# A change to a kernel

A Trainium2 kernel in raw Bass. Each change is traced through the code before it is run; then its result is given, and at the end why.

## The inputs

From the reference program:

~~~python
kernel_name = 'mk_xattn_ffn_d2_seqx_r8_496b78'
~~~

The reference program's inputs, by name, type and shape:

~~~text
x: float32 [64, 64, 256]
ctx_2048: float32 [64, 64, 256]
mask_BxS2_ik0: int32 [64, 64]
L0_xattn_W_q: float32 [64, 512]
L0_xattn_W_kv: float32 [64, 1024]
L0_xattn_W_out: float32 [512, 64]
L0_xattn_b_out: float32 [64]
L0_ffn_gate_w: float32 [16, 256]
L0_ffn_w1: float32 [16, 64, 256]
L0_ffn_w2: float32 [16, 256, 64]
L0_ffn_w3: float32 [16, 64, 256]
L0_ffn_ws_gate: float32 [256, 256]
L0_ffn_ws_up: float32 [256, 256]
L0_ffn_ws_down: float32 [256, 256]
L0_ffn_shared_gate_w: float32 [1, 256]
L1_xattn_Wq: float32 [256, 256]
L1_xattn_bq: float32 [256]
L1_xattn_Wk: float32 [256, 256]
L1_xattn_bk: float32 [256]
L1_xattn_Wv: float32 [256, 256]
L1_xattn_bv: float32 [256]
L1_xattn_Wo: float32 [256, 256]
L1_xattn_bo: float32 [256]
L1_xattn_ln_gamma: float32 [256]
L1_xattn_ln_beta: float32 [256]
L1_xattn_residual_scale: float32 []
L1_ffn_gate_w: float32 [32, 256]
L1_ffn_gate_b: float32 [32]
L1_ffn_w_gate: float32 [32, 256, 128]
L1_ffn_b_gate: float32 [32, 128]
L1_ffn_w_up: float32 [32, 256, 128]
L1_ffn_b_up: float32 [32, 128]
L1_ffn_w_down: float32 [32, 128, 256]
L1_ffn_b_down: float32 [32, 256]
~~~

## The kernel

This version passes the check below. Parts that the changes do not touch are left out, as marked.

~~~python
import concourse.bass as bass
from concourse import mybir
from contextlib import ExitStack
F32 = mybir.dt.float32
BF16 = mybir.dt.bfloat16
I32 = mybir.dt.int32
ALU = mybir.AluOpType
ACT = mybir.ActivationFunctionType
AX = mybir.AxisListType
P = 128
B, S, H = 64, 64, 256
T = B * S
NT = T // P
KT = H // P
EPS = 1e-5
A_HEADS = 8
A_DH = 64
A_N = H
# ... lines 19 to 28 left out
    def sbuf(self, name, shape, dt=F32):
        return self.ctx.enter_context(self.nc.sbuf_tensor(f"{self.name}_{name}", shape, dt))
    def psum(self, name, shape, dt=F32):
        return self.ctx.enter_context(self.nc.psum_tensor(f"{self.name}_{name}", shape, dt))
    def sem(self, name):
        semaphore = self.nc.alloc_semaphore(f"{self.name}_{name}")
        self.semaphores.append(semaphore)
        return semaphore
# ... lines 37 to 55 left out
    def sbuf(self, name, shape, dt=F32):
        if dt != F32:
            return self.stages.ctx.enter_context(self.nc.sbuf_tensor(f"{self.name}_{name}", shape, dt))
        words = 1
        for n in shape[1:]:
            words *= n
        first = self.used[0]
        self.used[0] += words
        view = self.arena[0:shape[0], first:first + words]
        if len(shape) == 2:
            return view
        dims = dict(zip("abcdef", shape[1:]))
        return view.rearrange(f"p ({' '.join(dims)}) -> p {' '.join(dims)}", **dims)
    def bank(self, first, count=1):
        return self.stages.banks[:, first, :] if count == 1 else self.stages.banks[:, first:first + count, :]
    def sem(self, name):
        semaphore = self.nc.alloc_semaphore(f"{self.name}_{name}")
        self.stages.semaphores.append(semaphore)
        return semaphore
def setup_attention_weights(ph, block, nc, ins, sb):
# ... lines 76 to 85 left out
    def _(sp):
        for c in range(2):
            sp.dma_start(wq[:, :, c, :], ins["wq"]).then_inc(weights_in, 16)
            sp.dma_start(wv[:, :, c, :], ins["wv"]).then_inc(weights_in, 16)
            sp.dma_start(sb["b_out"][c * S:(c + 1) * S, :], ins["b_out"]).then_inc(weights_in, 16)
        sp.dma_start(wk[:, :, :], ins["wk"]).then_inc(weights_in, 16)
        sp.dma_start(wo[:, :, :], ins["wo"]).then_inc(weights_in, 16)
    @block.gpsimd
    def _(pool):
# ... lines 95 to 98 left out
        pool.affine_select(out=sb["ident"][:, :], in_=sb["ident"][:, :], compare_op=ALU.not_equal, fill=1.0,
                           base=0, pattern=[[-1, P]], channel_multiplier=1).then_inc(zeroed, 1)
# ... lines 101 to 109 left out
        last.then_inc(folded, 1)
    @block.vector
    def _(dve):
        dve.wait_ge(folded, 1)
        nc.vector.tensor_scalar(sb["a_dup"][:, :], ps[:, 0, :], float(A_DH) ** -0.5, None, ALU.mult).then_inc(copied, 1)
        nc.vector.tensor_copy(sb["b_dup"][:, :], ps[:, 1, :]).then_inc(copied, 1)
        dve.wait_ge(copied, 2)
        dve.wait_ge(weights_in, 16 * 8)
def attention0(nc, ins, sb, scratch, later=(), later_written=None):
    TILE = 4
    TOTAL = NT * TILE
    BODY = 2 * TILE
    with ExitStack() as ctx:
# ... lines 123 to 130 stand in the diff
        shift = ph.sbuf("shift", [P, 1])
        q_sb = ph.sbuf("q_sb", [P, 2, 2, A_N])
        vb = ph.sbuf("vb", [P, 2, KT, 2, A_HEADS * S])
        prob = scratch[:, 0:16, :].rearrange("p (s c) n -> p s c n", s=4)
        prob_t = scratch[:, 16:32, :].rearrange("p (i b k x) (y n) -> p i b k (x y) n", i=2, b=2, k=2, n=P)
        negmax = ph.sbuf("negmax", [P, 2, 4])
        sums = ph.sbuf("sums", [P, 2, 4])
        rsum = ph.sbuf("rsum", [P, 2, 4])
        ps_s = ph.psum("ps_s", [P, 2, 4, A_N])
# ... lines 140 to 146 stand in the diff
        s_made, max_ready, exp_ready = ph.sem("s_made"), ph.sem("max_ready"), ph.sem("exp_ready")
        rsum_ready, prob_ready = ph.sem("rsum_ready"), ph.sem("prob_ready")
        t_made, t_ready = ph.sem("t_made"), ph.sem("t_ready")
        o_made, x_ready = ph.sem("o_made"), ph.sem("x_ready")
        passed = ph.sem("passed")
        block = ctx.enter_context(nc.Block())
        def done(eng, s, it, per, index):
            if isinstance(it, int):
                if it * per + index >= 0:
                    eng.wait_ge(s, it * per + index + 1)
            else:
                eng.wait_ge(s, it * per + (index + 1))
        def pair_done(eng, s, it, p):
            done(eng, s, it, BODY, p)
        def step_done(eng, s, it, n):
            done(eng, s, it, 2 * BODY, n)
# ... lines 163 to 173 stand in the diff
            def load(it, t):
                tile = it * 2 + t
                for c in range(2):
# ... lines 177 to 191 stand in the diff
                t, c = p // TILE, p % TILE
                kt, part = c % KT, c // KT
                if c == 0:
                    tile_done(pe, xn_ready, it, t)
                    tile_loaded(pe, it, t)
                pair_done(pe, v_ready, it, p - 1)
                pair_done(pe, x_ready, it, p - 4)
                for b in range(2):
                    half = slice(b * S, (b + 1) * S)
                    nc.tensor.matmul(ps_qo[:, b, A_N:2 * A_N], a_dup[half, c * P:(c + 1) * P],
                                     xn[half, t % 2, :], start=True, stop=True)
                for b in range(2):
                    half = slice(b * S, (b + 1) * S)
                    last = nc.tensor.matmul(ps_qo[:, b, 0:A_N], ctx_d[half, t % 2, b, kt * P:(kt + 1) * P],
                                            b_dup[half, part * A_N:(part + 1) * A_N], start=True, stop=True)
                last.then_inc(qv_made, 1)
            def scores(it, n):
                p, b = n // 2, n % 2
                pair_done(pe, q_ready, it, p)
                step_done(pe, exp_ready, it, n - 2)
                for qt in range(2):
                    for h in range(2):
                        half = slice(h * S, (h + 1) * S)
                        last = nc.tensor.matmul(ps_s[:, b, 2 * h + qt, :], q_sb[half, p % 2, b, qt * P:(qt + 1) * P],
                                                ctx_d[half, p // TILE % 2, b, :], start=True, stop=True)
                last.then_inc(s_made, 1)
            def transposes(it, n):
                step_done(pe, prob_ready, it, n)
                step_done(pe, t_ready, it, n - 1)
                pe.sem_inc(passed, 1)
# ... lines 222 to 228 left out
            def outputs(it, p):
                step_done(pe, t_ready, it, 2 * p + 1)
                if exists(it, p + 3):
                    pair_done(pe, v_ready, it, p + 3)
                else:
                    pair_done(pe, x_ready, it, p - 1)
                for h in range(2):
                    head = p % TILE * 2 + h
                    for kt in range(KT):
                        for b in range(2):
                            last = nc.tensor.matmul(ps_qo[b * S:(b + 1) * S, 0, 0:A_N],
                                                    vb[:, p // TILE % 2, kt, b, head * S:(head + 1) * S],
# ... lines 241 to 243 left out
            def period(it, r):
                if exists(it, r + 1):
                    scores(it, 2 * r + 2)
                if exists(it, r + 2):
                    queries_values(it, r + 2)
                if exists(it, r + 1):
                    scores(it, 2 * r + 3)
                if exists(it, r):
                    transposes(it, 2 * r)
                if exists(it, r - 1):
                    outputs(it, r - 1)
                if exists(it, r):
                    transposes(it, 2 * r + 1)
            run(pe, period)
        @block.scalar
        def _(act):
            def copy_queries(it, p):
                pair_done(act, qv_made, it, p)
                step_done(act, s_made, it, 2 * p - 3)
                nc.scalar.activation(q_sb[:, p % 2, :, :], ps_qo[:, :, A_N:2 * A_N], ACT.Copy).then_inc(q_ready, 1)
            def copy_values(it, v):
                t, c = v // TILE, v % TILE
                kt, part = c % KT, c // KT
                pair_done(act, qv_made, it, v)
# ... lines 268 to 273 stand in the diff
                pair_done(act, qv_made, it, t * TILE - 5)
                nc.scalar.activation(xn[:, t % 2, :], tile, ACT.Identity, bias=shift[:, 0:1], scale=rstd[:, 0:1])\
                    .then_inc(xn_ready, 1)
            def exps(it, n):
                step_done(act, max_ready, it, n)
                step_done(act, t_made, it, n - 4)
                step_done(act, rsum_ready, it, n - 2)
                for c in range(4):
                    last = nc.scalar.activation(prob[:, n % 4, c, :], ps_s[:, n % 2, c, :], ACT.Exp,
                                                bias=negmax[:, n % 2, c:c + 1], accum_out=sums[:, n % 2, c:c + 1])
                last.then_inc(exp_ready, 1)
            def period(it, r):
                if exists(it, r + 2):
                    copy_queries(it, r + 2)
                    copy_values(it, r + 2)
                if r % TILE == 1 and exists(it, r + TILE - 1):
                    norm_apply(it, r // TILE + 1)
# ... lines 291 to 310 stand in the diff
                                        negate=True).then_inc(max_ready, 1)
            def reciprocals(it, n):
                step_done(dve, exp_ready, it, n)
                step_done(dve, prob_ready, it, n - 2)
                nc.vector.reciprocal(rsum[:, n % 2, :], sums[:, n % 2, :]).then_inc(rsum_ready, 1)
            def copy_transposed(it, n):
                step_done(dve, t_made, it, n)
                pair_done(dve, o_made, it, n // 2 - 2)
                nc.vector.tensor_copy(prob_t[:, n // 2 % 2, n % 2, :, :, :].rearrange("p k c (d s) -> p d (k c) s", d=2),
                                      ps_t[:, :, :, :].rearrange("p d k (c s) -> p d (k c) s", s=S)).then_inc(t_ready, 1)
            def residual(it, p):
                tile = x_sb[:, bass.ds(it * 2 + p // TILE, 1), :].rearrange("p a n -> p (a n)")
                pair_done(dve, o_made, it, p)
                pair_done(dve, x_ready, it, p - 1)
                if p % TILE == TILE - 1:
                    nc.vector.scalar_tensor_tensor(out=tile, in0=ps_qo[:, 0, 0:A_N], scalar=sb["b_out"][:, 0:1], in1=tile,
                                                   op0=ALU.add, op1=ALU.add).then_inc(x_ready, 1)
                else:
                    nc.vector.tensor_tensor(tile, ps_qo[:, 0, 0:A_N], tile, ALU.add).then_inc(x_ready, 1)
            def period(it, r):
                if exists(it, r + 1):
                    maxima(it, 2 * r + 2)
                    maxima(it, 2 * r + 3)
                if exists(it, r):
                    copy_transposed(it, 2 * r)
                if exists(it, r + 1):
                    reciprocals(it, 2 * r + 2)
                if exists(it, r - 1):
                    residual(it, r - 1)
                if exists(it, r):
# ... lines 341 to 348 stand in the diff
        def _(pool):
            def normalise(it, n):
                step_done(pool, rsum_ready, it, n)
# ... lines 352 to 368 stand in the diff
                if exists(it, r + 1):
                    normalise(it, 2 * r + 3)
            run(pool, period)
GT = 4
NG = NT // GT
GN = GT * P
RW = H + 16
DEST, WEIGHT = H, H + 1
DUMP = T * GT
class Moe:
    def __init__(self, nc, name, experts, top, inner):
        self.name, self.E, self.K, self.I = name, experts, top, inner
        self.CAP = T + P
        self.NB = (T * top + experts * (P - 1)) // P + 1
# ... lines 383 to 388 left out
    def tables(self, ctx, nc):
# ... lines 390 to 394 left out
        self.chosen = sbt("_chosen", [P, NT, K], F32)
        self.iota = sbt("_iota", [P, GT * K, E], F32)
        self.region = sbt("_region", [P, GT, E], F32)
        self.total = sbt("_total", [P, E], BF16)
# ... lines 399 to 410 left out
def setup_constants(ph, block, nc, ins, sb, moes, zeroed):
# ... lines 412 to 415 left out
    def _(pool):
# ... lines 417 to 420 left out
        nc.gpsimd.iota(sb["block_iota"][:, :], pattern=[[1, 256]], base=0, channel_multiplier=0,
                       allow_small_or_imprecise_dtypes=True).then_inc(made, 1)
        pool.wait_ge(made, 5)
        nc.gpsimd.affine_select(out=sb["before"][:, :], in_=sb["before"][:, :], compare_op=ALU.is_gt, fill=0.0,
                                base=0, pattern=[[1, P]], channel_multiplier=-1).then_inc(made, 1)
        nc.gpsimd.affine_select(out=sb["upto"][:, :], in_=sb["upto"][:, :], compare_op=ALU.is_ge, fill=0.0,
                                base=0, pattern=[[1, P]], channel_multiplier=-1).then_inc(made, 1)
        for m in moes:
            nc.gpsimd.iota(m.iota[:, :, :], pattern=[[0, GT * m.K], [1, m.E]], base=0, channel_multiplier=0,
                           allow_small_or_imprecise_dtypes=True).then_inc(made, 1)
            nc.gpsimd.iota(m.region[:, :, :], pattern=[[0, GT], [m.CAP, m.E]], base=0, channel_multiplier=0,
                           allow_small_or_imprecise_dtypes=True).then_inc(made, 1)
            nc.gpsimd.iota(m.place[:, :, :, :], pattern=[[GT * P * m.K, NG], [1, m.K], [P * m.K, GT]], base=0,
                           channel_multiplier=m.K).then_inc(made, 1)
            nc.gpsimd.memset(m.total[:, :], 0.0).then_inc(made, 1)
        nc.gpsimd.iota(sb["zeros"][:, DEST:DEST + 1].bitcast(I32), pattern=[[0, 1]], base=DUMP,
# ... lines 437 to 439 left out
    def _(dve):
        dve.wait_ge(bias_in, 32)
        nc.vector.tensor_scalar(sb["bias1"][:, 1, :], sb["bias1"][:, 1, :], 1.0, None, ALU.add).then_inc(bias_raised, 1)
        dve.wait_ge(bias_raised, 1)
    @block.sync
    def _(sp):
        sp.dma_start(sb["bias1"][:, :, :], ins["bias_gu1"].rearrange("e (u n) -> e u n", u=2)).then_inc(bias_in, 16)
        sp.wait_ge(zeroed, 1)
        sp.dma_start(sb["b_down"][0:m1.E, :], ins["b_down1"]).then_inc(bias_in, 16)
class Tables:
    def __init__(self, ph, m, bias):
        E, NB = m.E, m.NB
        self.bias = bias
# ... lines 453 to 464 left out
class Entered:
    def __init__(self, m, tb, later_written, later_count):
        self.m, self.tb, self.later_written, self.later_count = m, tb, later_written, later_count
    def tables(self, eng):
        eng.wait_ge(self.tb.dve_done, 9 if self.tb.bias is None else 12)
    def __call__(self, pool):
        self.tables(pool)
        if self.tb.bias is not None:
# ... lines 473 to 476 left out
def block_tables(block, nc, sb, m, tb, ps, counts_final):
# ... lines 478 to 481 left out
    def _(pe):
        counts_final(pe)
        nc.tensor.matmul(ps[0][0:E, 0:1], m.total[:, :], sb["ones"][:, 0:1], start=True, stop=True)
        nc.tensor.matmul(ps[1][0:1, 0:E], sb["ones"][:, 0:1], m.total[:, :], start=True, stop=True).then_inc(pe_done, 1)
# ... lines 486 to 490 left out
        if tb.bias is not None:
            pe.wait_ge(dve_done, 12)
            for u in range(2):
                last = nc.tensor.matmul(ps[0][0:m.I, u * 256:u * 256 + NB], tb.bias[:, u, :], tb.of_block[:, :], start=True, stop=True)
            last.then_inc(tb.bias_made, 1)
    def pad(eng, engine_type, half):
        eng.wait_ge(tables_ready, 1)
        with eng.Fori(0, E // 8) as n:
            _, at = nc.values_load_multi_w_load_instructions(
                m.pad_row[0:1, bass.ds(n * 8 + 4 * half, 4)], (engine_type,), min_val=0, max_val=(E - 1) * m.CAP + T,
                skip_runtime_bounds_check_because="an expert has at most one row of each token")
            for row in at:
                eng.dma_start(m.rows_in[bass.ds(row, P), :], sb["zeros"][:, :]).then_inc(padded[half], 16)
# ... lines 504 to 507 left out
    def _(dve):
        dve.wait_ge(pe_done, 1)
        nc.vector.tensor_scalar(count[:, 0:1], ps[0][0:E, 0:1], float(P - 1), None, ALU.add).then_inc(dve_done, 1)
        nc.vector.tensor_tensor(m.pad_row[:, :], ps[1][0:1, 0:E], m.region[0:1, 0, :], ALU.add).then_inc(tables_ready, 1)
# ... lines 512 to 523 left out
        nc.vector.tensor_scalar(row[:, 0, :], ps[3][0:1, 0:NB], float(m.CAP), None, ALU.mult).then_inc(dve_done, 1)
        nc.vector.tensor_tensor(row[:, 1, :], sb["block_iota"][0:1, 0:NB], ps[3][0:1, 256:256 + NB], ALU.subtract).then_inc(dve_done, 1)
        dve.wait_ge(dve_done, 8)
        nc.vector.scalar_tensor_tensor(out=m.block_row[:, :], in0=row[:, 1, :], scalar=float(P), in1=row[:, 0, :],
                                       op0=ALU.mult, op1=ALU.add).then_inc(dve_done, 1)
        dve.wait_ge(dve_done, 9)
        if tb.bias is not None:
# ... lines 531 to 545 left out
def experts(stages, block, nc, sb, m, w_gu, w_down, bias, entered):
    NB, I = m.NB, m.I
    HALVES = P // I
    BODY, RING = 8, 4
    ph = Stage(stages, f"{m.name}_experts")
# ... lines 551 to 562 left out
    passed = ph.sem("passed")
    rows_loaded = [ph.sem(f"rows_loaded{n}") for n in range(BODY)]
# ... lines 565 to 568 left out
    gu_used = a_ready if bias is None else ph.sem("gu_used")
# ... lines 570 to 572 left out
    def done(eng, s, it, r):
        eng.wait_ge(s, it * BODY + (r + 1 + LD))
    def exists(it, r):
        return not isinstance(it, int) or 0 <= it * BODY + r < NP
    def run(eng, step):
# ... lines 578 to 583 left out
    def block_experts(engine_type):
        loaded = {}
        def of_pair(it, r):
            first = r // 2 * 2
            if (str(it), first) not in loaded:
                _, loaded[str(it), first] = nc.values_load_multi_w_load_instructions(
                    m.block_expert[0:1, bass.ds(it * (2 * BODY) + 2 * first, 4)], (engine_type,), min_val=0,
                    max_val=m.E - 1, skip_runtime_bounds_check_because="block_tables bounds it by the last expert")
            return loaded[str(it), first][2 * (r - first):2 * (r - first) + 2]
        return of_pair
    @block.sync
    def _(sp):
        top = m.E * m.CAP + (m.spare - 1) * P
        entered.tables(sp)
        def load(r):
# ... lines 599 to 606 left out
            for b in range(2):
                sp.dma_start(rows[:, r % BODY, b, :], m.rows_in[bass.ds(at[b], P), :]).then_inc(rows_loaded[r % BODY], 16)
# ... lines 609 to 611 left out
    def _(pe):
        pe.wait_ge(opened, 1)
        experts_of = block_experts(mybir.EngineType.PE)
        def transposes(it, q):
            pe.wait_ge(rows_loaded[q % BODY], it * 32 + 32 * (q // BODY + 1))
# ... lines 617 to 622 left out
        def gate_up(it, q):
# ... lines 624 to 626 left out
            pe.sem_inc(passed, 1)
# ... lines 628 to 633 left out
        def down(it, q):
# ... lines 635 to 637 left out
            pe.sem_inc(passed, 1)
            for b in range(2):
                weights = w_down[:, b, bass.ds(e[b], 1), :] if HALVES == 2 else w_down[:, bass.ds(e[b], 1), :]
# ... lines 641 to 643 left out
        def step(it, r):
            if exists(it, r + 2):
                transposes(it, r + 2)
            if exists(it, r + 1):
                gate_up(it, r + 1)
            if exists(it, r - 1):
# ... lines 650 to 652 left out
    def _(act):
        act.wait_ge(opened, 1)
        experts_of = block_experts(mybir.EngineType.Activation)
        def step(it, r):
            if exists(it, r + 2):
# ... lines 658 to 661 left out
            if exists(it, r + 2):
                e = experts_of(it, r + 2)
                for b in range(2):
                    last = nc.scalar.activation(w_now[:, r % 2, b, :, :].rearrange("p k n -> p (k n)"),
                                                w_gu[:, bass.ds(e[b], 1), :, :].rearrange("p a k n -> p (a k n)"), ACT.Copy)
                last.then_inc(w_ready, 1)
            if exists(it, r + 1):
                q = r + 1
                if bias is None:
# ... lines 671 to 680 left out
    def _(dve):
        dve.wait_ge(opened, 1)
        def clip(n):
            done(dve, gu_made, 0, n)
            done(dve, a_ready, 0, n - 2)
            for b in range(2):
                last = nc.vector.tensor_scalar(gate[:, n % 2, b, :], ps_gu[:, n % 2, 0, b, :],
                                               bias[:, 0, 2 * n + b:2 * n + b + 1], LIMIT, ALU.add, ALU.min)
            last.then_inc(gate_ready, 1)
            for b in range(2):
                last = nc.vector.tensor_scalar(up[:, n % 2, b, :], ps_gu[:, n % 2, 1, b, :],
                                               bias[:, 1, 2 * n + b:2 * n + b + 1], LIMIT + 1.0, ALU.add, ALU.min)
            last.then_inc(gu_used, 1)
        def product(n):
            done(dve, function_ready, 0, n)
            done(dve, y_made, 0, n - RING)
            if bias is None:
                for b in range(2):
                    last = nc.vector.tensor_tensor(act_t[half(b), n % RING, 0, :], glu[I:P, n % 2, b, :],
                                                   ps_gu[I:P, n % 2, 0, b, :], ALU.mult)
                last.then_inc(a_ready, 1)
            else:
                nc.vector.tensor_tensor(gate[:, n % 2, :, :], gate[:, n % 2, :, :], glu[:, n % 2, :, :], ALU.mult)\
                    .then_inc(glu_ready, 1)
                dve.wait_ge(glu_ready, n + 1)
                nc.vector.scalar_tensor_tensor(out=act_t[:, n % RING, :, :], in0=up[:, n % 2, :, :], scalar=1.0 - LIMIT,
                                               in1=gate[:, n % 2, :, :], op0=ALU.max, op1=ALU.mult).then_inc(a_ready, 1)
        def weigh(n):
# ... lines 709 to 711 left out
            for b in range(2):
                last = nc.vector.tensor_scalar(outs[:, n % RING, b, :], ps_y[:, n % 2, b, 0:H],
                                               rows[:, n % BODY, b, WEIGHT:WEIGHT + 1], None, ALU.mult)
# ... lines 715 to 723 left out
    def _(pool):
        for s in dict.fromkeys((x_made, x_ready, w_ready, gu_made, gate_ready, gu_used, function_ready, a_ready, y_made, y_ready)):
            pool.sem_inc(s, LD)
        entered(pool)
        pool.sem_inc(opened, 1)
        def store(it, r):
            done(pool, y_ready, it, r)
            pool.sem_inc(passed, 1)
# ... lines 732 to 738 left out
    def all_stored(eng):
        for n in range(RING):
            eng.wait_ge(rows_stored[n], 32 * (NP // RING))
    return all_stored
class Routing:
    def __init__(self, ph, nc, sb, m, wg, bias):
        ph = ph.part(f"{m.name}_routing")
        E, K = m.E, m.K
        self.nc, self.sb, self.m, self.wg, self.bias = nc, sb, m, wg, bias
# ... lines 748 to 787 left out
    def choose(self, dve, it, q, done):
# ... lines 789 to 793 left out
        else:
            nc.vector.tensor_tensor(self.logits[:, :, :], ps, self.bias[:, :].unsqueeze(1).to_broadcast([P, GT, E]),
                                    ALU.add).then_inc(self.logits_ready, 1)
        done(dve, self.logits_ready, it, q)
        dve.sem_inc(self.passed, 1)
# ... lines 799 to 802 left out
        dve.sem_inc(self.passed, 1)
# ... lines 804 to 827 left out
    def weigh(self, dve, it, q, done):
        nc, m = self.nc, self.m
        done(dve, self.powers_ready, it, q)
        nc.vector.tensor_reduce(self.share[:, 0, :], self.powers[:, :, :], AX.X, ALU.add).then_inc(self.weigh_steps, 1)
        dve.wait_ge(self.weigh_steps, it * 4 + (2 * q + 1))
        dve.sem_inc(self.passed, 1)
        nc.vector.reciprocal(self.share[:, 1, :], self.share[:, 0, :]).then_inc(self.weigh_steps, 1)
        dve.wait_ge(self.weigh_steps, it * 4 + (2 * q + 2))
        dve.sem_inc(self.passed, 1)
# ... lines 837 to 844 left out
            nc.tensor.matmul(out, sb["before"][:, :], self.mask[:, j, :], start=True, stop=False)
# ... lines 846 to 849 left out
    def place_rows(self, dve, it, q, done):
        nc, m, K, E = self.nc, self.m, self.m.K, self.m.E
        done(dve, self.ranks_made, it, q)
        nc.vector.tensor_tensor(self.place[:, :, :], self.ps[:, 0:GT * E].rearrange("p (j e) -> p j e", j=GT),
                                m.region[:, :, :], ALU.add).then_inc(self.place_ready, 1)
# ... lines 855 to 867 left out
        nc.vector.tensor_reduce(self.slots_f[:, :], self.picked[:, :, :], AX.X, ALU.add).then_inc(self.steps, 1)
        self.step_done(dve, it, q, 8)
        nc.vector.tensor_copy(self.slots[:, (it * 2 + q) % self.RING, :], self.slots_f[:, :]).then_inc(self.slots_ready, 1)
    def scatter(self, pool, it, q, xn, k, turn, done):
# ... lines 872 to 880 left out
        nc.gpsimd.tensor_copy(xn[:, :, WEIGHT], m.weight[:, it * 2 + q, k, :]).then_inc(self.tails_set, 1)
        pool.wait_ge(self.tails_set, turn + 1)
        for j in range(GT):
            n = j * m.K + k
            pool.indirect_dma_start(m.rows_in, bass.IndirectOffsetOnAxis(ap=self.slots[:, slot, n:n + 1], axis=0),
                                    xn[:, j, :], None).then_inc(self.scattered[slot], 16)
    def clear_tails(self, pool, xn):
        self.nc.gpsimd.memset(xn[:, :, :, H + 2:RW], 0.0).then_inc(self.tails_cleared, 1)
        pool.wait_ge(self.tails_cleared, 1)
    def mark_sent(self, pool, it, q):
# ... lines 891 to 893 left out
        pool.sem_inc(self.rows_sent, 1)
    def start(self, pool, lead):
        for s in (self.logits_made, self.logits_ready, self.mask_ready, self.ranks_made, self.place_ready,
                  self.slots_ready, self.behind_ready, self.weights_ready, self.powers_ready):
            pool.sem_inc(s, lead)
        pool.sem_inc(self.rows_sent, lead)
def shared_expert(stages, block, nc, sb, m, w, later, later_written, written_before):
    ph = Stage(stages, "shared")
    DEPTH = 4
    x_sb = sb["x"]
    stats = ph.sbuf("stats", [P, GT, 6])
    mv = ph.sbuf("mean_var", [P, GT, 2])
    vare = ph.sbuf("var_eps", [P, GT])
    rstd = ph.sbuf("rstd", [P, GT])
    xn = ph.sbuf("xn", [P, DEPTH, GT, RW])
# ... lines 909 to 917 left out
    opened, passed = ph.sem("opened"), ph.sem("passed")
    rt.passed = passed
    norm_steps = ph.sem("norm_steps")
    rstd_ready, xn_ready = ph.sem("rstd_ready"), ph.sem("xn_ready")
# ... lines 922 to 928 left out
    def done(eng, s, it, q):
        eng.wait_ge(s, it * 2 + (q + 1 + LEAD))
    def exists(it, q):
        return not isinstance(it, int) or it * 2 + q < NG
# ... lines 933 to 1048 left out
    def _(pool):
        for s in (rstd_ready, xn_ready, xt_made, xt_ready, *gu_made, *silu_ready, *h_ready,
                  sg_ready, *o_made, *x_ready):
            pool.sem_inc(s, LEAD)
        rt.start(pool, LEAD)
        pool.sem_inc(opened, 1)
# ... lines 1055 to 1075 left out
def norm_statistics(nc, dve, x_sb, it, q, stats, mv, vare, norm_steps, passed):
    base = it * 6 + 3 * q
    for j in range(GT):
        last = nc.vector.bn_stats(stats[:, j, :], x_sb[:, bass.ds((it * 2 + q) * GT + j, 1), :].rearrange("p a n -> p (a n)"))
    last.then_inc(norm_steps, 1)
    dve.wait_ge(norm_steps, base + 1)
    dve.sem_inc(passed, 1)
    for j in range(GT):
        last = nc.vector.bn_aggr(mv[:, j, :], stats[:, j, :])
    last.then_inc(norm_steps, 1)
    dve.wait_ge(norm_steps, base + 2)
    nc.vector.tensor_scalar(vare[:, :], mv[:, :, 1], EPS, None, ALU.add).then_inc(norm_steps, 1)
def norm_deviation(nc, pool, sb, it, q, vare, rstd, norm_steps, xn_ready, rstd_ready, done):
    pool.wait_ge(norm_steps, it * 6 + 3 * (q + 1))
    done(pool, xn_ready, it, q - 1)
    nc.gpsimd.tensor_tensor(rstd[:, :], vare[:, :], sb["minus_half"][:, 0:1].to_broadcast([P, GT]), ALU.pow)\
        .then_inc(rstd_ready, 1)
# ... lines 1093 to 1100 left out
def combine0(stages, block, nc, sb, m, all_stored):
    K, DEPTH = m.K, 8
    ph = Stage(stages, "combine0")
    got = ph.sbuf("rows_got", [P, DEPTH, K, H])
    both = ph.sbuf("both", [P, 2, H])
    loaded = [ph.sem(f"rows_loaded{n}") for n in range(DEPTH)]
    summed, used = ph.sem("pairs_summed"), ph.sem("rows_used")
    @block.sync
    def _(sp):
        all_stored(sp)
        for t in range(NT):
            if t >= DEPTH:
                sp.wait_ge(summed, t - DEPTH + 1)
            sp.dma_start(got[:, t % DEPTH, :, :], m.by_token[t * P * K:(t + 1) * P * K, :].rearrange("(p k) h -> p k h", k=K))\
              .then_inc(loaded[t % DEPTH], 16)
    @block.vector
    def _(dve):
        for t in range(NT + 1):
            if t < NT:
                dve.wait_ge(loaded[t % DEPTH], 16 * (t // DEPTH + 1))
# ... lines 1121 to 1128 left out
        dve.wait_ge(used, NT)
C_HEADS = 16
C_DH = H // C_HEADS
C_HALF = C_HEADS // KT
VW = C_DH + 1
def attention1(stages, block, nc, ins, sb, m, w, region, later, later_written, written_before):
    ph = Stage(stages, "attn1")
    x_sb, ident = sb["x"], sb["ident"]
# ... lines 1137 to 1167 left out
    opened, passed = ph.sem("opened"), ph.sem("passed")
    rt.passed = passed
    loaded = [ph.sem("ct_loaded0"), ph.sem("ct_loaded1")]
# ... lines 1171 to 1185 left out
    BODY = 2 * GT
    def gdone(eng, s, it, q):
        eng.wait_ge(s, it * 2 + (q + 1 + LG))
    def tdone(eng, s, it, r):
        eng.wait_ge(s, it * BODY + (r + 1 + LT))
    def use_done(eng, s, it, u):
        eng.wait_ge(s, it * (2 * USES) + (u + 1 + USES))
# ... lines 1193 to 1208 left out
    def _(sp):
        def load(it, q):
            sp.dma_start(ct[:, q % 2, :, :], ins["ctx_t"][:, :, bass.ds((it * 2 + q) * GN, GN)]).then_inc(loaded[q % 2], 16)
# ... lines 1212 to 1221 left out
    def _(pe):
        pe.wait_ge(opened, 1)
        def ct_loaded(it, q):
            pe.wait_ge(loaded[q % 2], it * 16 + 16 * (q // 2 + 1))
# ... lines 1226 to 1413 left out
    def _(dve):
# ... lines 1415 to 1440 left out
        def delta_statistics(it, r):
            base = it * (3 * BODY) + 3 * r
            tdone(dve, y_made, it, r)
            tdone(dve, scaled_ready, it, r - 2)
            nc.vector.tensor_tensor(delta[:, r % 2, :], ps_c[:, 256:512], w["bo"][:, :], ALU.add).then_inc(delta_ready, 1)
            tdone(dve, delta_ready, it, r)
            dve.sem_inc(passed, 1)
            nc.vector.bn_stats(stats_d[:, r % 2, :], delta[:, r % 2, :]).then_inc(steps_d, 1)
            dve.wait_ge(steps_d, base + 1)
            dve.sem_inc(passed, 1)
            nc.vector.bn_aggr(mv_d[:, r % 2, :], stats_d[:, r % 2, :]).then_inc(steps_d, 1)
            dve.wait_ge(steps_d, base + 2)
            nc.vector.tensor_scalar(vare_d[:, r % 2:r % 2 + 1], mv_d[:, r % 2, 1:2], w["rs"][:, 1:2], EPS,
                                    ALU.mult, ALU.add).then_inc(steps_d, 1)
        def residual(it, r):
# ... lines 1456 to 1459 left out
            nc.vector.scalar_tensor_tensor(out=scaled[:, :], in0=delta[:, r % 2, :], scalar=mv_d[:, r % 2, 0:1],
                                           in1=w["gamma"][:, :], op0=ALU.subtract, op1=ALU.mult).then_inc(scaled_ready, 1)
            tdone(dve, scaled_ready, it, r)
            nc.vector.scalar_tensor_tensor(out=tile, in0=scaled[:, :], scalar=rstd_d[:, r % 2:r % 2 + 1],
                                           in1=xb[:, r % 2, :], op0=ALU.mult, op1=ALU.add).then_inc(x_ready, 1)
# ... lines 1465 to 1499 left out
    def _(pool):
        for s in by_group:
            pool.sem_inc(s, LG)
        for s in by_tile.values():
            pool.sem_inc(s, LT)
        for s in (bank_made, bank_free):
            pool.sem_inc(s, 2)
        rt.start(pool, LG)
        pool.sem_inc(opened, 1)
# ... lines 1509 to 1511 left out
        def add_beta(it, r):
            tdone(pool, scaled_ready, it, r - 2)
            tdone(pool, x_ready, it, r - 2)
            nc.gpsimd.tensor_tensor(xb[:, r % 2, :], x_sb[:, bass.ds(it * BODY + r, 1), :].rearrange("p a n -> p (a n)"),
                                    w["beta"][:, :], ALU.add).then_inc(xb_ready, 1)
# ... lines 1517 to 1551 left out
def setup_attention1(ph, block, nc, ins, sb, w):
# ... lines 1553 to 1558 left out
    loaded, steps, masked = ph.sem("weights_loaded"), ph.sem("scale_steps"), ph.sem("mask_steps")
    names = ("q", "k", "v", "o", "gate")
    @block.sync
    def _(sp):
        for n in names:
            sp.dma_start(w[n][:, :, :], ins["w_" + n]).then_inc(loaded, 16)
        for n in ("bq", "bk"):
            sp.dma_start(w[n][:, :], ins[n]).then_inc(loaded, 16)
        sp.dma_start(bv[:, :], ins["bv"]).then_inc(loaded, 16)
        for n in ("bo", "beta", "gamma", "gate_b"):
            sp.dma_start(w[n][:, :], ins[n].broadcast_to([P, w[n].shape[1]])).then_inc(loaded, 16)
        sp.dma_start(rs[:, :], ins["rs"].broadcast_to([P, 1])).then_inc(loaded, 16)
        sp.dma_start(mask_i[:, :], ins["mask"]).then_inc(loaded, 16)
    @block.vector
    def _(dve):
        dve.wait_ge(loaded, 16 * 14)
        nc.vector.tensor_copy(bv_wide[:, :, :], bv[:, :].unsqueeze(2).to_broadcast([P, KT, P])).then_inc(steps, 1)
        nc.vector.tensor_scalar(w["bq"][:, :], w["bq"][:, :], C_DH ** -0.5, None, ALU.mult).then_inc(steps, 1)
# ... lines 1577 to 1581 left out
        nc.vector.tensor_tensor(w["rs"][:, 1:2], w["rs"][:, 0:1], w["rs"][:, 0:1], ALU.mult).then_inc(steps, 1)
        nc.vector.tensor_scalar(w["gamma"][:, :], w["gamma"][:, :], w["rs"][:, 0:1], None, ALU.mult).then_inc(steps, 1)
# ... lines 1584 to 1589 left out
        nc.vector.tensor_tensor(w["bo"][:, :], ps_b[:, 0:H], w["bo"][:, :], ALU.add).then_inc(steps, 1)
        dve.wait_ge(steps, 6)
    @block.tensor
    def _(pe):
        pe.wait_ge(loaded, 16 * 14)
# ... lines 1595 to 1599 left out
    def _(pool):
# ... lines 1601 to 1604 left out
        nc.gpsimd.affine_select(out=head_mask[:, :], in_=head_mask[:, :], compare_op=ALU.is_ge, fill=0.0,
                                base=0, pattern=[[-C_DH, C_HALF]], channel_multiplier=1).then_inc(made, 1)
        pool.wait_ge(made, 2)
        nc.gpsimd.affine_select(out=head_mask[:, :], in_=head_mask[:, :], compare_op=ALU.is_gt, fill=0.0,
                                base=C_DH, pattern=[[C_DH, C_HALF]], channel_multiplier=-1).then_inc(made, 1)
        pool.wait_ge(made, 3)
        nc.gpsimd.tensor_tensor(w["strip_mask"][:, :], head_mask[:, 0:4], head_mask[:, 4:8], ALU.add).then_inc(made, 1)
        pool.wait_ge(made, 4)
def combine1(stages, block, nc, sb, m, out, region, all_stored):
    K, E, DEPTH = m.K, m.E, 8
    ph = Stage(stages, "combine1", region)
# ... lines 1616 to 1627 left out
    loaded = [ph.sem(f"rows_loaded{n}") for n in range(DEPTH)]
# ... lines 1629 to 1631 left out
    def _(sp):
        all_stored(sp)
        for t in range(NT):
            if t >= DEPTH:
                sp.wait_ge(paired, t - DEPTH + 1)
            sp.dma_start(got[:, t % DEPTH, :, :], m.by_token[t * P * K:(t + 1) * P * K, :].rearrange("(p k) h -> p k h", k=K))\
              .then_inc(loaded[t % DEPTH], 16)
# ... lines 1639 to 1672 left out
    def _(dve):
        def expert_weights(g):
# ... lines 1675 to 1678 left out
            nc.vector.tensor_tensor(weighted[:, :, :, :], onehot[:, :, :, :],
                                    m.weight[:, g, :, :].rearrange("p k j -> p j k").unsqueeze(3)
                                    .to_broadcast([P, GT, K, E]), ALU.mult).then_inc(expert_steps, 1)
# ... lines 1682 to 1684 left out
            nc.vector.tensor_reduce(by_expert[:, g % 2, :, :], weighted[:, :, :, :].rearrange("p j k e -> p j e k"),
                                    AX.X, ALU.add).then_inc(expert_ready, 1)
        def add_pairs(t):
            dve.wait_ge(loaded[t % DEPTH], 16 * (t // DEPTH + 1))
# ... lines 1689 to 1692 left out
        def add_sum(t):
            dve.wait_ge(summed, t + 1)
            nc.vector.tensor_tensor(sb["x"][:, t, :], ps_sum[:, t % BANKS, 0:H], sb["x"][:, t, :], ALU.add).then_inc(used, 1)
# ... lines 1696 to 1705 left out
        dve.wait_ge(used, NT)
    @block.gpsimd
    def _(pool):
# ... lines 1709 to 1711 left out
        pool.wait_ge(stored, 16 * NT)
# ... lines 1713 to 1806 left out
def kernel(**inputs):
# ... lines 1808 to 1811 left out
    arrays, ins = {}, {}
    for name, a in _layouts({n: np.asarray(a) for n, a in inputs.items()}).items():
        arrays["in_" + name] = np.ascontiguousarray(a)
        ins[name] = nc.dram_tensor("in_" + name, a.shape, mybir.dt.from_np(a.dtype), kind="ExternalInput").ap()
# ... lines 1816 to 1819 left out
~~~

## The check

Each version is built for the chip and then run in the instruction-level simulator with its race detector on. The run must end, and the outputs must be finite and agree with the reference within bounds. A version can fail by a data race, a semaphore race, a deadlock, NaN or inf, wrong values, a read of memory that it has not written, or a refusal by the build. The simulator fills memory that was never written with NaN and refuses most reads of bytes that still belong to an earlier tile.

## Change 1, to the kernel above

~~~diff
--- before.py
+++ after.py
@@ -123,8 +123,9 @@
         ph = Phase(ctx, nc, "attn0")
         x_sb, a_dup, b_dup, ctx_d, ident = sb["x"], sb["a_dup"], sb["b_dup"], sb["ctx_d"], sb["ident"]
         xn = ph.sbuf("xn", [P, 2, A_N])
-        stats = ph.sbuf("stats", [P, 6])
-        mv = ph.sbuf("mean_var", [P, 2])
+        total = ph.sbuf("row_sum", [P, 1])
+        squares = ph.sbuf("row_squares", [P, 1])
+        over_n = ph.sbuf("over_n", [P, 2])
         vare = ph.sbuf("var_eps", [P, 1])
         rstd = ph.sbuf("rstd", [P, 1])
         negmean = ph.sbuf("negmean", [P, 1])
@@ -140,7 +141,9 @@
         ps_t = ph.psum("ps_t", [P, 2, KT, A_N])
         ps_qo = ph.psum("ps_qo", [P, 2, 2 * A_N])
         loaded = [ph.sem("tile_loaded0"), ph.sem("tile_loaded1")]
-        ln_steps = ph.sem("ln_steps")
+        x_loaded = [ph.sem("x_loaded0"), ph.sem("x_loaded1")]
+        total_ready, mean_ready, squares_ready = ph.sem("total_ready"), ph.sem("mean_ready"), ph.sem("squares_ready")
+        over_n_set, vare_ready = ph.sem("over_n_set"), ph.sem("vare_ready")
         rstd_ready, shift_ready = ph.sem("rstd_ready"), ph.sem("shift_ready")
         xn_ready = ph.sem("xn_ready")
         qv_made, q_ready, v_ready = ph.sem("qv_made"), ph.sem("q_ready"), ph.sem("v_ready")
@@ -163,11 +166,13 @@
         def tile_done(eng, s, it, t):
             done(eng, s, it, 2, t)
         def tile_loaded(eng, it, t):
-            eng.wait_ge(loaded[t % 2], it * 48 + 48 * (t // 2 + 1))
+            eng.wait_ge(loaded[t % 2], 32 * (t // 2 + 1))
+        def rows_loaded(eng, t):
+            eng.wait_ge(x_loaded[t % 2], 16 * (t // 2 + 1))
         def exists(it, p):
             return not isinstance(it, int) or 0 <= it * BODY + p < TOTAL
         def run(eng, period):
-            for r in range(-5, TOTAL + 1):
+            for r in range(-6, TOTAL + 1):
                 period(0, r)
         @block.sync
         def _(sp):
@@ -177,15 +182,21 @@
                     sp.dma_start(ctx_d[c * S:(c + 1) * S, t % 2, :, :],
                                  ins["ctx"][bass.ds(tile * 2, 2), :, :].rearrange("b s n -> s b n"))\
                       .then_inc(loaded[t % 2], 16)
-                sp.dma_start(x_sb[:, bass.ds(tile, 1), :].rearrange("p a n -> p (a n)"),
-                             ins["x"][bass.ds(tile * P, P), :]).then_inc(loaded[t % 2], 16)
+            def load_rows(t):
+                sp.dma_start(x_sb[:, bass.ds(t, 1), :].rearrange("p a n -> p (a n)"),
+                             ins["x"][bass.ds(t * P, P), :]).then_inc(x_loaded[t % 2], 16)
+            load_rows(0)
             load(0, 0)
+            load_rows(1)
             load(0, 1)
+            load_rows(2)
             for into, source in later:
                 sp.dma_start(into, source).then_inc(later_written, 16)
             for t in range(NT - 2):
                 step_done(sp, s_made, 0, 2 * TILE * t + 2 * TILE - 1)
                 load(0, t + 2)
+                if t + 3 < NT:
+                    load_rows(t + 3)
         @block.tensor
         def _(pe):
             def queries_values(it, p):
@@ -268,6 +279,18 @@
                 pair_done(act, o_made, it, t * TILE - 5)
                 nc.scalar.activation(vb[:, t % 2, kt, :, part * A_N:(part + 1) * A_N], ps_qo[:, :, 0:A_N], ACT.Copy)\
                     .then_inc(v_ready, 1)
+            def row_sums(it, t):
+                tile = x_sb[:, bass.ds(it * 2 + t, 1), :].rearrange("p a n -> p (a n)")
+                rows_loaded(act, t)
+                pair_done(act, qv_made, it, t * TILE - 5)
+                tile_done(act, squares_ready, it, t - 1)
+                nc.scalar.activation(xn[:, t % 2, :], tile, ACT.Identity, accum_out=total[:, 0:1]).then_inc(total_ready, 1)
+            def row_squares(it, t):
+                tile = x_sb[:, bass.ds(it * 2 + t, 1), :].rearrange("p a n -> p (a n)")
+                tile_done(act, mean_ready, it, t)
+                tile_done(act, vare_ready, it, t - 1)
+                nc.scalar.activation(xn[:, t % 2, :], tile, ACT.Square, bias=negmean[:, 0:1], accum_out=squares[:, 0:1])\
+                    .then_inc(squares_ready, 1)
             def norm_apply(it, t):
                 tile = x_sb[:, bass.ds(it * 2 + t, 1), :].rearrange("p a n -> p (a n)")
                 tile_done(act, shift_ready, it, t)
@@ -291,20 +314,13 @@
                 for b in range(2):
                     if exists(it, r + 1):
                         exps(it, 2 * r + 2 + b)
+                if r % TILE == 2 and exists(it, r + TILE + 2):
+                    row_sums(it, r // TILE + 2)
+                if r % TILE == 3 and exists(it, r + TILE + 1):
+                    row_squares(it, r // TILE + 2)
             run(act, period)
         @block.vector
         def _(dve):
-            def norm_statistics(it, t):
-                tile = x_sb[:, bass.ds(it * 2 + t, 1), :].rearrange("p a n -> p (a n)")
-                base = it * 8 + 4 * t
-                tile_loaded(dve, it, t)
-                nc.vector.bn_stats(stats[:, :], tile).then_inc(ln_steps, 1)
-                dve.wait_ge(ln_steps, base + 1)
-                dve.sem_inc(passed, 1)
-                nc.vector.bn_aggr(mv[:, :], stats[:, :]).then_inc(ln_steps, 1)
-                dve.wait_ge(ln_steps, base + 2)
-                nc.vector.tensor_scalar(vare[:, :], mv[:, 1:2], EPS, None, ALU.add).then_inc(ln_steps, 1)
-                nc.vector.tensor_scalar(negmean[:, :], mv[:, 0:1], -1.0, None, ALU.mult).then_inc(ln_steps, 1)
             def maxima(it, n):
                 step_done(dve, s_made, it, n)
                 nc.vector.tensor_reduce(negmax[:, n % 2, :], ps_s[:, n % 2, :, :], AX.X, ALU.max,
@@ -341,8 +357,6 @@
                     copy_transposed(it, 2 * r + 1)
                 if exists(it, r + 1):
                     reciprocals(it, 2 * r + 3)
-                if r % TILE == 3 and exists(it, r + TILE + 1):
-                    norm_statistics(it, r // TILE + 2)
             run(dve, period)
             pair_done(dve, x_ready, NT // 2 - 1, BODY - 1)
         @block.gpsimd
@@ -352,17 +366,28 @@
                 nc.gpsimd.tensor_tensor(prob[:, n % 4, :, :], prob[:, n % 4, :, :],
                                         rsum[:, n % 2, :].unsqueeze(2).to_broadcast([P, 4, A_N]),
                                         ALU.mult).then_inc(prob_ready, 1)
+            def mean(it, t):
+                tile_done(pool, total_ready, it, t)
+                tile_done(pool, shift_ready, it, t - 1)
+                nc.gpsimd.tensor_tensor(negmean[:, :], total[:, :], over_n[:, 0:1], ALU.mult).then_inc(mean_ready, 1)
             def inverse_deviation(it, t):
-                pool.wait_ge(ln_steps, it * 8 + 4 * (t + 1))
+                tile_done(pool, squares_ready, it, t)
+                tile_done(pool, rstd_ready, it, t - 1)
+                nc.gpsimd.tensor_scalar(vare[:, :], squares[:, :], 1.0 / A_N, EPS, ALU.mult, ALU.add).then_inc(vare_ready, 1)
+                tile_done(pool, vare_ready, it, t)
                 tile_done(pool, xn_ready, it, t - 1)
                 nc.gpsimd.tensor_tensor(rstd[:, :], vare[:, :], sb["minus_half"][:, :], ALU.pow)\
                     .then_inc(rstd_ready, 1)
             def mean_shift(it, t):
                 tile_done(pool, rstd_ready, it, t)
                 nc.gpsimd.tensor_tensor(shift[:, :], negmean[:, :], rstd[:, :], ALU.mult).then_inc(shift_ready, 1)
+            nc.gpsimd.memset(over_n[:, :], -1.0 / A_N).then_inc(over_n_set, 1)
+            pool.wait_ge(over_n_set, 1)
             def period(it, r):
                 if exists(it, r + 1):
                     normalise(it, 2 * r + 2)
+                if r % TILE == 3 and exists(it, r + TILE + 1):
+                    mean(it, r // TILE + 2)
                 if r % TILE == 0 and exists(it, r + TILE):
                     inverse_deviation(it, r // TILE + 1)
                     mean_shift(it, r // TILE + 1)
~~~

### Trace

1. Hunks in order.
   - Buffers: `stats`, `mv` go; `total`, `squares` [P,1] and `over_n` [P,2] come.
   - Semaphores: `ln_steps` goes; `x_loaded[0..1]`, `total_ready`, `mean_ready`, `squares_ready`, `over_n_set`, `vare_ready` come.
   - `tile_loaded` now wants 32 per tile; the new `rows_loaded` wants 16 per tile on `x_loaded[t % 2]`. `run` starts at -6.
   - Sync: x rows get their own DMA `load_rows`, with tiles 0, 1, 2 up front and then t+3 inside the loop.
   - Scalar: `row_sums`, `row_squares` added.
   - Vector: `norm_statistics` and its call removed.
   - Pool: `mean` added, variance scaling moved into `inverse_deviation`, a memset of `over_n` added.

2. Schedule of the new steps, NT = 32, TILE = 4, TOTAL = 128.
   - `row_sums`: `r % 4 == 2`, exists(r+6). At r=-6, t = -2+2 = 0. In general r = 4t-6; for t=31, r=118 and exists(124) holds.
   - `row_squares` and `mean`: r = 4t-5, first at r=-5, last at r=119.
   - `inverse_deviation`: r = 4t-4. `norm_apply`: r = 4t-3. The PE's `queries_values(4t)`: r = 4t-2.
   - Each runs 32 times, and at r=-6 nothing else exists. The range is complete.

3. Arithmetic. `over_n` = -1/256, so `negmean = -sum/256`. Square with bias `negmean` sums (x-mean)²; `vare = squares/256 + EPS`; `rstd = vare^-0.5`; `shift = negmean*rstd`; `norm_apply` gives x*rstd + shift. This matches the removed bn_stats path. `accum_out` on a [P,1] column has the form `exps` already has. The values agree, provided the rows read are the right ones.

4. Operand legality. The Pool ops touch only SBUF: `tensor_tensor` of [P,1] operands, `tensor_scalar` with two immediates, a memset. The activations read SBUF and write SBUF. The first read of `over_n` follows `pool.wait_ge(over_n_set, 1)`. The new tiles add a few words per partition. Nothing here gives the build a reason to refuse.

5. Are `total`, `squares` and `negmean` reused safely?
   - `row_sums(t)` overwrites `total` after `squares_ready` for t-1. That follows `mean_ready(t-1)`, so `mean(t-1)` has read it.
   - `row_squares(t)` overwrites `squares` after `vare_ready(t-1)`, which is the reader's own increment.
   - `mean(t)` overwrites `negmean` after `shift_ready(t-1)`. `mean_shift(t-1)` has then read it, and so has `row_squares(t-1)`, through rstd, vare and squares.
   - `vare` is rewritten after `rstd_ready(t-1)`; `rstd` and `shift` after `xn_ready(t-1)`.
   All six are covered.

6. `xn` now serves as a dump for both passes. Is slot t%2 still being read? Its last reader is `queries_values(4(t-2)+3)` = 4t-5, and `row_sums` has `pair_done(act, qv_made, it, t * TILE - 5)`. For t=2 this waits for qv_made ≥ 4; for t=0 and 1 the index is negative and there is no earlier reader. `row_squares(t)` follows `mean_ready(t)`, which follows `total_ready(t)`; `norm_apply(t)` follows `shift_ready(t)`. The three writes are ordered by semaphores, not by queue position.

7. Deadlock? Take t=1.
   - Scalar r=-2: `row_sums(1)` waits squares_ready ≥ 1, given by scalar r=-5.
   - Scalar r=-1: `row_squares(1)` waits mean_ready ≥ 2, from Pool r=-1. That comes after `normalise(0)`, which needs rsum_ready ≥ 1, which needs exp_ready ≥ 1, from scalar's own r=-1 `exps`, issued before `row_squares`.
   - A middle trip, t=10: scalar r=35 issues `exps(72)`, `exps(73)`, then `row_squares(10)`. Pool needs only `normalise(72)` before `mean(10)`. `row_sums(10)` at r=34 waits for qv_made of pair 35, a PE step of r=33 that needs v_ready of pair 34 from scalar r=32.
   No cycle appears.

8. Waits lost with `norm_statistics`: `tile_loaded(dve, ...)`. Who orders the vector's `residual` read of the x tile after its DMA? `residual(4t)` waits for `o_made`. The PE's outputs follow `queries_values`, which waits `xn_ready(t)`, which follows the scalar engine's `rows_loaded(t)`. The chain holds exactly as far as `rows_loaded(t)` really proves that tile t landed. That makes the DMA count the next question.

9. `loaded`: two ctx DMAs of 16 per tile give 32. `load(0, t+2)` is issued only after s_made = 8t+8, and the PE has waited for tile t's 32 before those scores. At most one tile is outstanding per semaphore, so 32*(t//2+1) is exact.

10. `x_loaded` in steady state: `load_rows(t + 3)` adds to `x_loaded[(t+1) % 2]`, last used by tile t+1. It is issued after s_made ≥ 8t+8. Those scores need exp_ready of step 8t+5, which scalar issues at r=4t+1, after `row_sums(t+1)` at r=4t-2 with its wait. For t=0, tile 3 shares with tile 1 and `row_sums(1)` has passed. For t=28, tile 31 shares with tile 29, passed. Inside the loop it is ordered.

11. `x_loaded` in the prologue: `load_rows(0)`, `load(0, 0)`, `load_rows(1)`, `load(0, 1)`, `load_rows(2)`. There is no wait among them. Tiles 0 and 2 both give 16 to `x_loaded[0]`. Scalar's `row_sums(0)` waits `x_loaded[0] >= 16`. Nothing makes the issue of `load_rows(2)` follow that wait, so up to 32 can arrive while scalar is waiting for 16.

12. Does the shared sync queue keep tile 0's increments first? The Trainium skill on DMA says completion is not FIFO per issuing engine. It says that two in-flight DMAs on one semaphore let the later one's engine completions fill the earlier one's count, and asks for one semaphore per in-flight slot. Both transfers cover 128 partitions and so use 16 engines each. One engine may post both its increments while another has not finished tile 0. The wait at 16 then passes with part of tile 0 missing. Queue order does not close this.

13. Could another wait shield it? `row_squares(0)` and `norm_apply(0)` rest on the same `rows_loaded(0)`. The PE's `tile_loaded` covers only `loaded`. No other wait on tile 0's rows exists. `rows_loaded(2)` wants 32, the full sum, and is exact; `rows_loaded(1)` wants 16 on `x_loaded[1]`, where tile 3 comes only after s_made ≥ 8, so it too is exact. The fault is confined to the first wait.

14. Weighing. Arithmetic, reuse of the small buffers, `xn` slots and progress all hold. The one open place is `x_loaded[0] >= 16`, which increments of either `load_rows(0)` or `load_rows(2)` can meet. It is structural, since both DMAs are issued with no wait between them on every schedule. The resulting unordered read of `x_sb` tile 0 is its consequence and ranks second. The forecast is that the race detector will report a semaphore race at the first row wait. A pass remains possible if the checker treats DMAs of one queue as completing in order.

Verdict before the run: it fails with a semaphore race (chance of passing: 15 in 100).

### Result

The version failed with a semaphore race.

~~~text
SemaphoreRace: SP (I-245) increments semaphore 103:attn0_x_loaded0 from 16 to 32 and is not ordered after Activation (I-8882)'s wait for it >= 16, which can be met by SP (I-239) (incremented it to 16) and also by this update: on hardware the wait may pass after either.
~~~

## Trying a fix

Steps 11 and 12 found this: SP's I-239 is `load_rows(0)`, I-245 `load_rows(2)`, both on semaphore 103; Activation's I-8882 is `rows_loaded(act, 0)`. The second increment must follow the first's full 16; an SP wait there needs no extra semaphore.

~~~diff
--- before.py
+++ after.py
@@ -190,4 +190,5 @@
             load_rows(1)
             load(0, 1)
+            sp.wait_ge(x_loaded[0], 16)
             load_rows(2)
             for into, source in later:
~~~

With the wait, tile 2's increments are issued only after all 16 of tile 0 have arrived, so a count of 16 on `x_loaded[0]` proves tile 0 alone. Tiles 1 and 3 are separated by `s_made`. SP waits only for its own earlier DMA, so no cycle arises. The count of 32 for tile 2 is unchanged. The remaining risk is a fault in the new row-sum chain that this message hid; the waits traced there hold. Chance of passing: 90 in 100.

The patched version passed the check.

The run confirms that the wait before `load_rows(2)` removes the reported race and that none appeared behind it; the patched version was not run on a chip. It cures the fault: tile 2's increments start only once tile 0's 16 are in. It gives up the overlap of tile 2's row load and the `later` loads with tile 0's row load. "must follow the first's full 16" is too strong: following Activation's wait also serves, as when `load_rows(2)` stands after the loop's first `step_done`.

## Why change 1 failed

The deciding rule: an increment that a wait for at least a count does not count is safe when it is ordered after that wait or after the increments that the wait counts; here the increments of `load_rows(2)` were ordered after neither. The original kernel put x rows on `loaded[t % 2]`, with only tiles 0 and 1 issued ahead.

A run on a chip could go wrong: the Trainium skill on DMA reports stale partitions seen on trn2 from two in-flight DMAs sharing a semaphore. Here tile 0's sums could read rows not yet landed (not run).

The trace in hindsight. The forecast was right, and by the real cause. Steps 11 and 12 decided it, and both hold. Recounted: `exps(8t+5)` at r=4t+1, `row_sums(t+1)` at r=4t-2, the s_made threshold 8t+8, and qv_made index 4t-5 all agree with the code. The result settles step 14's doubt whether same-queue DMAs might be taken as completing in order. The patched version keeps the new normalisation chain, so the check found nothing against the reuse and progress findings of steps 5 to 7. No second independent fault was named. Step 4 left the space total unformed, and the pass shows that it fits.

To carry over. When DMAs share a rotation of semaphores, ask of each increment that an earlier wait does not count whether it is ordered after that wait or after the increments that the wait counts. Three early tiles on a `t % 2` pair, issued with no wait between them, leave one wait that two transfers can meet.
